# A change to a kernel

A Trainium2 kernel in raw Bass. Each change is traced through the code before it is run; then its result is given, and at the end why.

## The inputs

The reference program's inputs, by name, type and shape:

~~~text
x: float32 [6250, 128]
src: int32 [106250]
dst: int32 [106250]
edge_attr_20: float32 [106250, 20]
edge_weight: float32 [106250]
L0_gnn_phi_w1: float32 [3, 256, 256]
L0_gnn_phi_b1: float32 [3, 256]
L0_gnn_phi_w2: float32 [3, 256, 128]
L0_gnn_phi_b2: float32 [3, 128]
L0_gnn_psi_w1: float32 [3, 128, 256]
L0_gnn_psi_b1: float32 [3, 256]
L0_gnn_psi_w2: float32 [3, 256, 128]
L0_gnn_psi_b2: float32 [3, 128]
L0_gnn_proj_w: float32 [128, 128]
L0_gnn_proj_b: float32 [128]
L1_gnn_W_in2f: float32 [128, 128]
L1_gnn_W_f1: float32 [20, 128]
L1_gnn_b_f1: float32 [128]
L1_gnn_W_f2: float32 [128, 128]
L1_gnn_b_f2: float32 [128]
L1_gnn_W_o1: float32 [128, 128]
L1_gnn_b_o1: float32 [128]
L1_gnn_W_o2: float32 [128, 128]
L1_gnn_b_o2: float32 [128]
~~~

## The kernel

This version passes the check below. Parts that the changes do not touch are left out, as marked.

~~~python
import numpy as np
import concourse.bass as bass
from concourse import mybir
from contextlib import ExitStack
F32 = mybir.dt.float32
BF16 = mybir.dt.bfloat16
I32 = mybir.dt.int32
ALU = mybir.AluOpType
ACT = mybir.ActivationFunctionType
P = 128
NODES, EDGES, D, H, RBF, LAYERS = 6250, 106250, 128, 256, 20, 3
TILES = 4
GROUP = TILES * P
UNROLL = 4
GROUPS = -(-EDGES // (GROUP * UNROLL)) * UNROLL
AHEAD = 4
TABLE = (GROUPS + AHEAD) * TILES
WIN = 42
WIN3 = 3 * WIN
CHUNK = 512
CHUNKS = -(-NODES // CHUNK)
NPAD = CHUNK * CHUNKS
CT = CHUNK // P
NB = -(-NODES // P)
STEP = 8
STEPS = GROUPS * TILES // STEP
SORTED = -(-(GROUPS * TILES + NB) // (TILES * UNROLL)) * TILES * UNROLL
TAIL = SORTED - GROUPS * TILES
SPARE = SORTED + NB
ROW = D + 1
LOG2 = float(np.log(2.0))
EPS = 1e-5
FULL_TILES, REST = NODES // P, NODES % P
def build(nc, xT, xN, src, dst, rcut, fT, phi_w1, phi_b1, phi_w2, phi_b2, psi_w1, psi_b1, psi_w2,
          psi_b2, psi_b2_last, proj_w, proj_b, w_in2f, w_f1, b_f1, w_f2, b_f2, w_o1, b_o1, w_o2, b_o2, out):
    ctx = ExitStack()
    with ctx:
        def sb(name, shape, dt=F32):
            return ctx.enter_context(nc.sbuf_tensor(name, shape, dt))
        def ps(name, shape, dt=F32):
            return ctx.enter_context(nc.psum_tensor(name, shape, dt))
        def sem(name):
            return ctx.enter_context(nc.semaphore(name))
        B_d = [nc.dram_tensor(f"B_table{l}", [NPAD, H], F32, kind="Internal").ap() for l in range(LAYERS)]
        A3_d = [nc.dram_tensor(f"A_table{l}", [NPAD * 3, H], BF16, kind="Internal").ap() for l in range(LAYERS)]
        hf3_d = nc.dram_tensor("filter_table", [NPAD * 3, D], BF16, kind="Internal").ap()
        sorted_d = nc.dram_tensor("sorted_messages", [(SPARE + NB) * P, ROW], F32, kind="Internal").ap()
        w1 = sb("w1", [P, LAYERS, 2 * H])
        w2 = sb("w2", [P, LAYERS, 2, D])
        v1 = sb("v1", [P, LAYERS, H])
        v2 = sb("v2", [P, LAYERS, 2, D])
        b1_bc = sb("b1_bc", [P, LAYERS, H])
        b2_col = sb("b2_col", [P, LAYERS])
        c1_col = sb("c1_col", [P, LAYERS, 2])
        c2_col = sb("c2_col", [P, LAYERS])
        c2_bc = sb("c2_bc", [P, D])
        pw = sb("pw", [P, D])
        pb_col = sb("pb_col", [P, 1])
        win2f = sb("win2f", [P, D])
        wf1 = sb("wf1", [RBF, D])
        wf2 = sb("wf2", [P, D])
        wo1 = sb("wo1", [P, D])
        wo2 = sb("wo2", [P, D])
        bf1_col = sb("bf1_col", [P, 1])
        bo1_col = sb("bo1_col", [P, 1])
        bo2_bc = sb("bo2_bc", [P, D])
        bf2_row = sb("bf2_row", [P, D])
        first_row = sb("first_row", [P, P])
        ones = sb("ones", [P, P])
        ident_b = sb("ident_b", [P, P], BF16)
        ident = sb("ident", [P, P])
        iota3 = sb("iota3", [P, WIN3], BF16)
        iota1 = sb("iota1", [P, WIN])
        src_t = sb("src_t", [P, TABLE], I32)
        dst_f = sb("dst_f", [P, TABLE])
        base_i = sb("base_i", [1, GROUPS + AHEAD], I32)
        iota_b = sb("iota_b", [P, NB])
        below = sb("below", [P, P], BF16)
        not_below = sb("not_below", [P, P], BF16)
        idx = sb("idx", [P, UNROLL * TILES], I32)
        G = sb("G", [P, UNROLL, TILES * H])
        A3 = sb("A3", [WIN3, UNROLL, H], BF16)
        hot3 = sb("hot3", [P, 2, TILES, WIN3], BF16)
        hotT = sb("hotT", [WIN3, 2, GROUP], BF16)
        hot = sb("hot", [P, UNROLL, TILES, WIN])
        M = sb("M", [P, 2, TILES * H])
        agg = sb("agg", [P, 3, NPAD])
        inv = sb("inv", [P, NPAD])
        hT = sb("hT", [P, NPAD])
        st4 = sb("st4", [P, CT, 6])
        stats = sb("stats", [P, CHUNKS * CT, 6])
        mean = sb("mean", [P, CHUNKS * CT])
        zeros = sb("zeros", [P, 1])
        veps = sb("veps", [P, CHUNKS * CT])
        std = sb("std", [P, CHUNKS * CT])
        rstd = sb("rstd", [P, CHUNKS * CT])
        x1 = inv[:, :].rearrange("p (t d) -> p t d", d=D)
        m_b = G[:, 0, 0:CHUNK]
        t_b = G[:, 0, CHUNK:2 * CHUNK]
        u_b = G[:, 1, :].rearrange("p (h n) -> p h n", h=2)
        r_b = G[:, 2, 0:CHUNK]
        xres = G[:, 2, CHUNK:2 * CHUNK]
        h_b = G[:, 3, 0:CHUNK]
        x_b = G[:, 3, CHUNK:2 * CHUNK]
# ... lines 105 to 114 left out
        def part(n, dt=F32):
            at = taken[0]
            taken[0] += n
            assert taken[0] <= 2 * NPAD
            words = zone[:, at:at + n]
            return words if dt == F32 else words.bitcast(dt)
        bucket_f = part(GROUPS * TILES)
        place_f = part(GROUPS * TILES)
# ... lines 123 to 144 left out
        PX = ps("PX", [P, 4, 512])
        PO = ps("PO", [P, 2, 512])
        PT = ps("PT", [P, 2, 512])
        PTb = [PT[:, s, :].bitcast(BF16) for s in range(2)]
        tab_bank = [PO, PT]
        s_w = sem("weights_in")
        s_tab = sem("edge_tables_in")
# ... lines 152 to 158 left out
        s_tr = sem("hot_transposed")
        s_hotT = sem("hotT_ready")
# ... lines 161 to 231 left out
        N_W = 24
# ... lines 233 to 235 left out
        def _(sp):
# ... lines 237 to 273 left out
            def stored(eng, n):
                for half in range(2):
                    eng.wait_ge(s_store[half], (n + 1) * CHUNKS * 32)
            def load_window(l, g, u):
                c = l * GROUPS + g
                if not (isinstance(c, int) and c < UNROLL):
                    sp.wait_ge(s_X, c - UNROLL + 1)
                b = sp.value_load(base_i[0:1, bass.ds(g, 1)], min_val=0, max_val=NODES)
                table, width = (A3_d[l], H) if l < LAYERS else (hf3_d, D)
                sp.dma_start(A3[:, u, 0:width], table[bass.ds(b * 3, WIN3), :]).then_inc(s_win[u], 16)
            with nc.allow_non_contiguous_dma(reason="rows of a table"):
# ... lines 285 to 312 left out
                def load_f(i, u):
                    g = i * UNROLL + u
                    if not (isinstance(g, int) and g < UNROLL):
                        sp.wait_ge(s_Z, g - UNROLL + 1)
                    sp.dma_start(fbuf[:, u, :], fT[:, bass.ds(g * GROUP, GROUP)]).then_inc(s_f[u], 16)
# ... lines 318 to 327 left out
                def load_rows(i, u):
                    g = i * UNROLL + u
                    if not (isinstance(g, int) and g < UNROLL):
                        sp.wait_ge(s_seg1, g - UNROLL + 1)
                    sp.dma_start(rows[:, u, :, :], sorted_d[bass.ds(g * GROUP, GROUP), :].rearrange(
                        "(t p) w -> p t w", p=P)).then_inc(s_row[u], 16)
# ... lines 334 to 349 left out
        def _(pool):
            pool.memset(bf2_row[:, :], 0.0).then_inc(s_pool0, 1)
            pool.memset(first_row[:, :], 0.0).then_inc(s_pool0, 1)
            pool.memset(ident[:, :], 0.0).then_inc(s_pool0, 1)
            pool.memset(ones[:, :], 1.0).then_inc(s_pool0, 1)
            pool.iota(iota1[:, :], pattern=[[1, WIN]], base=0, channel_multiplier=0,
                      allow_small_or_imprecise_dtypes=True).then_inc(s_pool0, 1)
            pool.iota(iota3[:, :], pattern=[[1, WIN], [0, 3]], base=0, channel_multiplier=0,
                      allow_small_or_imprecise_dtypes=True).then_inc(s_pool0, 1)
            pool.memset(zeros[:, :], 0.0).then_inc(s_pool0, 1)
            pool.iota(iota_b[:, :], pattern=[[1, NB]], base=0, channel_multiplier=0,
                      allow_small_or_imprecise_dtypes=True).then_inc(s_pool0, 1)
            pool.memset(below[:, :], 1.0).then_inc(s_pool0, 1)
            pool.memset(not_below[:, :], 1.0).then_inc(s_pool0, 1)
# ... lines 364 to 375 left out
            def third_part(n, k):
                for half in range(2):
                    q = (n * CHUNKS + k) * 2 + half
                    pool.wait_ge(s_am, q + 1)
                    pool.tensor_tensor(out=A3st[:, half, :, 2, :], in0=Ar, in1=A3st[:, half, :, 1, :],
                                       op=ALU.subtract).then_inc(s_lo, 1)
            def rows_in_out(l, i):
                for u in range(UNROLL):
                    c = l * GROUPS + i * UNROLL + u
                    if u % 2 == 0:
                        pool.wait_ge(s_idx, l * (GROUPS // 2) + i * 2 + u // 2 + (1 if l < LAYERS else 3))
                    if l < LAYERS and not (isinstance(c, int) and c < UNROLL):
                        pool.wait_ge(s_add, c - UNROLL + 1)
                    if l == LAYERS:
                        pool.wait_ge(s_prod, i * UNROLL + u + 1)
                    pool.reg_add(last_row, row_before, 1)
                    for j in range(TILES):
                        at = bass.IndirectOffsetOnAxis(ap=idx[:, u * TILES + j:u * TILES + j + 1], axis=0)
                        if l < LAYERS:
                            pool.indirect_dma_start(
                                out=G[:, u, j * H:(j + 1) * H], out_offset=None, in_=B_d[l][:, :], in_offset=at,
                                bounds_check=last_row, oob_is_err=False).then_inc(s_G[u], 16)
                        else:
                            pool.indirect_dma_start(
                                out=sorted_d[:, :], out_offset=at, in_=rows[:, u, j, :], in_offset=None,
                                bounds_check=last_row, oob_is_err=False).then_inc(s_G[u], 16)
            with pool.Fori(0, CHUNKS, 1) as k:
                third_part(0, k)
# ... lines 404 to 421 left out
            pool.iota(iota_t, pattern=[[1, SORTED]], base=0, channel_multiplier=0,
                      allow_small_or_imprecise_dtypes=True).then_inc(s_zero, 1)
            pool.memset(zero_rows, 0.0).then_inc(s_zero, 1)
            with pool.Fori(0, CHUNKS, 1) as k:
# ... lines 426 to 434 left out
        def _(act):
# ... lines 436 to 438 left out
            def copy_B(n, k):
                for half in range(2):
                    q = (n * CHUNKS + k) * 2 + half
                    act.wait_ge(s_at, 3 * q + 1)
                    if not (isinstance(q, int) and q < 2):
                        act.wait_ge(s_store[half], (n * CHUNKS + k) * 32)
                    act.activation(Bst[:, half, :, :], tab_bank[half][:, :, H:2 * H], ACT.Copy).then_inc(s_bev, 1)
            def hotT_copy(c, s):
                act.wait_ge(s_tr, c + 1)
                if not (isinstance(c, int) and c < 2):
                    act.wait_ge(s_X, c - 1)
                act.activation(hotT[:, s, :], PTb[s][0:WIN3, 0:GROUP], ACT.Copy).then_inc(s_hotT, 1)
            def edge_step(l, g, u):
                c = l * GROUPS + g
                hotT_copy(c + 1, (u + 1) % 2)
                act.wait_ge(s_add, c + 1)
                act.activation(M[:, u % 2, :], M[:, u % 2, :], ACT.Relu).then_inc(s_M, 1)
# ... lines 456 to 459 left out
            for l in range(LAYERS):
                for u in range(UNROLL):
                    edge_step(l, u, u)
                with act.Fori(1, GROUPS // UNROLL, 1) as i:
                    for u in range(UNROLL):
                        edge_step(l, i * UNROLL + u, u)
                with act.Fori(0, CHUNKS, 1) as k:
                    kk = l * CHUNKS + k
# ... lines 468 to 478 left out
            def softplus_parts(c, s):
                act.wait_ge(s_Z, c + 1)
                act.activation(a_b, PX[:, s, :], ACT.Abs, bias=bf1_col[:, 0:1]).then_inc(s_abs, 1)
                act.wait_ge(s_abs, c + 1)
                act.activation(e_b, a_b, ACT.Exp, scale=-1.0).then_inc(s_exp, 1)
                act.wait_ge(s_exp, c + 1)
                if not (isinstance(c, int) and c < 1):
                    act.wait_ge(s_sp, c)
                act.activation(l_b, e_b, ACT.Ln, bias=1.0).then_inc(s_ln, 1)
            def filter_step(i, u):
                g = i * UNROLL + u
                hotT_copy(LAYERS * GROUPS + g + 1, (u + 1) % 2)
                act.wait_ge(s_X, LAYERS * GROUPS + g + 1)
                if not (isinstance(g, int) and g < 2):
                    act.wait_ge(s_prod, g - 1)
                act.activation(xj_b[:, u % 2, :], PO[:, u % 2, :], ACT.Copy).then_inc(s_xj, 1)
                softplus_parts(g + 1, (u + 1) % 2)
            act.wait_ge(s_place, 1)
# ... lines 497 to 507 left out
                act.wait_ge(s_oa, 3 * k + 2)
                act.activation(xres, t_b, ACT.Ln, bias=1.0).then_inc(s_oa, 1)
            act.wait_ge(s_var, 2)
            act.activation(std[:, :], veps[:, :], ACT.Sqrt).then_inc(s_std, 1)
        @block.tensor
        def _(pe):
            pe.wait_ge(s_w, 16 * (N_W + 1))
            pe.wait_ge(s_pool0, 14)
            pe.wait_ge(s_c, 3)
            last = pe.matmul(PX[:, 0, 0:GROUPS + AHEAD], first_row[:, :], dst_f[:, 0:TABLE:TILES],
                             start=True, stop=True).then_inc(s_bb, 1)
            def tables(n, k):
                pe.wait_ge(s_h, n * CHUNKS + k + 1)
                for half in range(2):
                    q = (n * CHUNKS + k) * 2 + half
                    if not (isinstance(q, int) and q < 2):
                        pe.wait_ge(s_bev, q - 1)
                        pe.wait_ge(s_am, q - 1)
                    for t in range(2):
                        mm = pe.matmul(tab_bank[half][:, t, :],
                                       h_b[:, (2 * half + t) * P:(2 * half + t + 1) * P],
                                       w1[:, n, :], start=True, stop=True)
                    mm.then_inc(s_tp, 1)
            def transposes(c, s):
                pe.wait_ge(s_hot, c + 1)
                if not (isinstance(c, int) and c < 2):
                    pe.wait_ge(s_hotT, c - 1)
                for j in range(TILES):
                    mm = pe.transpose(PTb[s][0:WIN3, j * P:(j + 1) * P], hot3[:, s, j, :], ident_b[:, :])
                mm.then_inc(s_tr, 1)
            def sum_messages(l, c, s, u4):
                pe.wait_ge(s_M, c + 1)
                if not (isinstance(c, int) and c < 2):
                    pe.wait_ge(s_acc, c - 1)
                for h in range(3 if l == 0 else 2):
                    for j in range(TILES):
                        left = ones[:, :] if h == 2 else M[:, s, j * H + h * P:j * H + (h + 1) * P]
                        mm = pe.matmul(PO[:, s, h * WIN:(h + 1) * WIN], left, hot[:, u4, j, :],
                                       start=(j == 0), stop=(j == TILES - 1))
                mm.then_inc(s_seg, 1)
            def edge_step(l, i, u, first=False):
                c = l * GROUPS + i * UNROLL + u
                pe.wait_ge(s_hotT, c + 1)
                pe.wait_ge(s_win[u], (l * (GROUPS // UNROLL) + i + 1) * 16)
                if not (isinstance(c, int) and c < 2):
                    pe.wait_ge(s_add, c - 1)
                for j in range(TILES):
                    mm = pe.matmul(PX[:, 2 * (u % 2) + j // 2, (j % 2) * H:(j % 2 + 1) * H],
                                   hotT[:, u % 2, j * P:(j + 1) * P], A3[:, u, :], start=True, stop=True)
                mm.then_inc(s_X, 1)
                transposes(c + 1, (u + 1) % 2)
                if not first:
                    sum_messages(l, c - 1, (u - 1) % 2, (u - 1) % UNROLL)
            pe.wait_ge(s_c, 6)
            tables(0, 0)
            with pe.Fori(1, CHUNKS, 1) as k:
                tables(0, k)
            pe.wait_ge(s_bev, 2 * CHUNKS)
            pe.wait_ge(s_am, 2 * CHUNKS)
            transposes(0, 0)
            for l in range(LAYERS):
                for u in range(UNROLL):
                    edge_step(l, 0, u, first=u == 0)
                with pe.Fori(1, GROUPS // UNROLL, 1) as i:
                    for u in range(UNROLL):
                        edge_step(l, i, u)
                sum_messages(l, (l + 1) * GROUPS - 1, 1, UNROLL - 1)
                pe.wait_ge(s_acc, (l + 1) * GROUPS)
                pe.wait_ge(s_hotT, (l + 1) * GROUPS + 1)
                with pe.Fori(0, CHUNKS, 1) as k:
                    kk = l * CHUNKS + k
                    for h in range(2):
# ... lines 580 to 582 left out
                    for h in range(2):
                        mm = pe.matmul(PX[:, 1 + h, :], v1[:, l, h * P:(h + 1) * P], m_b, start=True, stop=True)
                    mm.then_inc(s_u, 1)
                    if l == 0:
                        pe.matmul(PX[:, 0, :], pw[:, :], hT[:, chunk(k)], start=True, stop=True)
                    pe.wait_ge(s_ur, 2 * kk + 2)
                    if l < LAYERS - 1:
# ... lines 590 to 592 left out
                        tables(l + 1, k)
                    else:
                        for t in range(CT):
                            for h in range(2):
# ... lines 597 to 603 left out
            with pe.Fori(0, CHUNKS, 1) as k:
# ... lines 605 to 609 left out
                for t in range(CT):
                    mm = pe.matmul(PX[:, 1, t * D:(t + 1) * D], m_b[:, t * P:(t + 1) * P], win2f[:, :],
                                   start=True, stop=True)
                mm.then_inc(s_hf, 1)
            def hidden(g, s, u4, step):
                pe.wait_ge(s_f[u4], (step + 1) * 16)
                if not (isinstance(g, int) and g < 2):
                    pe.wait_ge(s_abs, g - 1)
                    pe.wait_ge(s_q, g - 1)
                pe.matmul(PX[:, s, :], wf1[:, :], fbuf[:, u4, :], start=True, stop=True).then_inc(s_Z, 1)
            pe.wait_ge(s_hs, 3 * CHUNKS)
            pe.wait_ge(s_cnt, NB)
            pe.matmul(PX[:, 0, 0:NB], ones[:, :], many, start=True, stop=True).then_inc(s_tot, 1)
            pe.wait_ge(s_start, 1)
            pe.matmul(PX[:, 1, 0:NB], first_row[:, :], starts, start=True, stop=True, skip_group_check=True)
            pe.matmul(PX[0:NB, 2, 0:1], ends_last, first_row[:, 0:1], start=True, stop=True).then_inc(s_run, 1)
            pe.wait_ge(s_mask, 1)
            for n in range(2):
                mm = pe.matmul(PX[:, 2 + n, 0:SORTED // 2], ones[0:NB, :],
                               M[0:NB, 0, n * (SORTED // 2):(n + 1) * (SORTED // 2)], start=True, stop=True)
            mm.then_inc(s_tb, 1)
            def sort_step(n, s):
                pe.wait_ge(s_ob, n + 1)
                for t in range(STEP):
                    mm = pe.matmul(PX[:, 1, 0:NB], below[:, :], one_bucket[:, s, t, :],
                                   start=False, stop=True, skip_group_check=True)
                mm.then_inc(s_pre, 1)
                pe.wait_ge(s_ps, n + 1)
                for t in range(STEP):
                    mm = pe.matmul(PX[:, 1, 0:NB], not_below[:, :], one_bucket[:, s, t, :],
                                   start=False, stop=True, skip_group_check=True)
                mm.then_inc(s_cum, 1)
            with pe.Fori(0, STEPS // 2, 1) as n:
                for s in range(2):
                    sort_step(n * 2 + s, s)
            def filter_step(i, u):
                g = i * UNROLL + u
                c = LAYERS * GROUPS + g
                if u == UNROLL - 1:
                    hidden(g + 1, 0, 0, i + 1)
                else:
                    hidden(g + 1, (u + 1) % 2, u + 1, i)
                pe.wait_ge(s_hotT, c + 1)
                pe.wait_ge(s_win[u], (LAYERS * (GROUPS // UNROLL) + i + 1) * 16)
                if not (isinstance(g, int) and g < 2):
                    pe.wait_ge(s_xj, g - 1)
                    pe.wait_ge(s_prod, g - 1)
                for j in range(TILES):
                    mm = pe.matmul(PO[:, u % 2, j * D:(j + 1) * D], hotT[:, u % 2, j * P:(j + 1) * P],
                                   A3[:, u, 0:D], start=True, stop=True)
                mm.then_inc(s_X, 1)
                transposes(c + 1, (u + 1) % 2)
                pe.wait_ge(s_sp, g + 1)
                pe.matmul(PX[:, 2 + u % 2, :].rearrange("p (t d) -> p t d", d=D), first_row[:, :],
                          bf2_row[:, :].unsqueeze(1).to_broadcast([P, TILES, D]),
                          start=True, stop=True, skip_group_check=True)
                for j in range(TILES):
                    mm = pe.matmul(PX[:, 2 + u % 2, j * D:(j + 1) * D], sp_b[:, u % 2, j * P:(j + 1) * P],
                                   wf2[:, :], start=False, stop=True, skip_group_check=True)
                mm.then_inc(s_Y, 1)
            hidden(0, 0, 0, 0)
# ... lines 671 to 675 left out
            pe.wait_ge(s_prod, GROUPS)
            pe.wait_ge(s_abs, GROUPS + 1)
            pe.wait_ge(s_q, GROUPS + 1)
            def sum_sorted(i, u):
                g = i * UNROLL + u
                pe.wait_ge(s_hot128, g + 1)
                if not (isinstance(g, int) and g < 2):
                    pe.wait_ge(s_acc1, (g - 1) * TILES)
                for j in range(TILES):
                    mm = pe.matmul(PX[:, u % 2, j * P:(j + 1) * P], rows[:, u, j, 0:D], hot128[:, u % 2, j, :],
                                   start=True, stop=True)
                mm.then_inc(s_seg1, 1)
            for u in range(UNROLL):
                sum_sorted(0, u)
            with pe.Fori(1, SORTED // TILES // UNROLL, 1) as i:
                for u in range(UNROLL):
                    sum_sorted(i, u)
            pe.wait_ge(s_acc1, SORTED)
            with pe.Fori(0, CHUNKS, 1) as k:
                pe.matmul(PX[:, 0, :], wo1[:, :], agg[:, 0, chunk(k)], start=True, stop=True).then_inc(s_o1, 1)
                pe.wait_ge(s_osp, k + 1)
                for t in range(CT):
                    mm = pe.matmul(PX[:, 3, t * D:(t + 1) * D], sp_b[:, 0, t * P:(t + 1) * P], wo2[:, :],
                                   start=True, stop=True)
                mm.then_inc(s_o2, 1)
                pe.wait_ge(s_y2, k + 1)
        @block.vector
        def _(dve):
            dve.wait_ge(s_w, 16 * (N_W + 1))
            dve.wait_ge(s_tab, 48)
            dve.wait_ge(s_pool0, 14)
            dve.tensor_copy(dst_f[:, :], G[:, 0, 0:TABLE].bitcast(I32)).then_inc(s_c, 1)
            dve.tensor_tensor(out=w1[:, :, 0:H], in0=w1[:, :, 0:H], in1=w1[:, :, H:2 * H],
                              op=ALU.subtract).then_inc(s_c, 1)
            dve.tensor_copy(ident_b[:, :], ident[:, :]).then_inc(s_c, 1)
            dve.tensor_copy(idx[:, :], src_t[:, 0:UNROLL * TILES]).then_inc(s_idx, 2)
            dve.wait_ge(s_bb, 1)
            bases = PX[:, 0, 0:GROUPS + AHEAD]
            dve.tensor_copy(base_i[:, :], bases[0:1, :]).then_inc(s_c, 1)
            dve.tensor_copy(G[:, 1, 0:GROUPS + AHEAD], bases).then_inc(s_c, 1)
            dve.wait_ge(s_c, 5)
            by_tile = dst_f[:, :].rearrange("p (g j) -> p g j", j=TILES)
            dve.tensor_tensor(out=by_tile, in0=by_tile,
                              in1=G[:, 1, 0:GROUPS + AHEAD].unsqueeze(2).to_broadcast([P, GROUPS + AHEAD, TILES]),
                              op=ALU.subtract).then_inc(s_c, 1)
            dve.wait_ge(s_c, 6)
            def split_A(n, k):
                for half in range(2):
                    tt = n * CHUNKS + k
                    q = tt * 2 + half
                    dve.wait_ge(s_tp, q + 1)
                    dve.tensor_tensor(out=Af, in0=tab_bank[half][:, :, 0:H],
                                      in1=b1_bc[:, n:n + 1, :].to_broadcast([P, 2, H]), op=ALU.add).then_inc(s_at, 1)
                    if not (isinstance(q, int) and q < 2):
                        dve.wait_ge(s_store[half], tt * 32)
                    dve.wait_ge(s_at, q * 3 + 1)
                    dve.tensor_copy(A3st[:, half, :, 0, :], Af).then_inc(s_at, 1)
                    dve.wait_ge(s_at, q * 3 + 2)
                    if not (isinstance(q, int) and q < 1):
                        dve.wait_ge(s_lo, q)
                    dve.tensor_tensor(out=Ar, in0=Af, in1=A3st[:, half, :, 0, :], op=ALU.subtract).then_inc(s_at, 1)
                    dve.wait_ge(s_at, q * 3 + 3)
                    dve.tensor_copy(A3st[:, half, :, 1, :], Ar).then_inc(s_am, 1)
            def build_hot(c, g, s, u4, sums=True):
                if not (isinstance(c, int) and c < 2):
                    dve.wait_ge(s_tr, c - 1)
                if sums and not (isinstance(c, int) and c < UNROLL):
                    dve.wait_ge(s_seg, c - UNROLL + 1)
                for j in range(TILES):
                    col = dst_f[:, bass.ds(g * TILES + j, 1)]
                    if sums:
                        dve.tensor_scalar(hot[:, u4, j, :], iota1[:, :], col, None, ALU.is_equal)
                    last = dve.tensor_scalar(hot3[:, s, j, :], iota3[:, :], col, None, ALU.is_equal)
                last.then_inc(s_hot, 1)
            def accumulate(l, c, g, s):
                dve.wait_ge(s_seg, c + 1)
                if not (isinstance(c, int) and c < 1):
                    dve.wait_ge(s_acc, c)
                n = 3 if l == 0 else 2
                b = dve.value_load(base_i[0:1, bass.ds(g, 1)], min_val=0, max_val=NODES)
                window = agg[:, 0:n, bass.ds(b, WIN)]
                dve.tensor_tensor(out=window, in0=window,
                                  in1=PO[:, s, 0:n * WIN].rearrange("p (h w) -> p h w", w=WIN),
                                  op=ALU.add).then_inc(s_acc, 1)
            def stage(g, u):
                dve.tensor_copy(idx[:, (u - 1) * TILES:(u + 1) * TILES],
                                src_t[:, bass.ds((g - 1 + UNROLL) * TILES, 2 * TILES)]).then_inc(s_idx, 1)
            def edge_step(l, i, u, first=False):
                g = i * UNROLL + u
                c = l * GROUPS + g
                build_hot(c + 1, g + 1, (u + 1) % 2, (u + 1) % UNROLL)
                dve.wait_ge(s_G[u], (l * (GROUPS // UNROLL) + i + 1) * TILES * 16)
                dve.wait_ge(s_X, c + 1)
                if not (isinstance(c, int) and c < 2):
                    dve.wait_ge(s_seg, c - 1)
                dve.tensor_tensor(out=M[:, u % 2, :],
                                  in0=PX[:, 2 * (u % 2):2 * (u % 2) + 2, :].rearrange("p b f -> p (b f)"),
                                  in1=G[:, u, :], op=ALU.add).then_inc(s_add, 1)
                if u % 2:
                    stage(g, u)
                if not first:
                    accumulate(l, c - 1, g - 1, (u - 1) % 2)
            def statistics(k, n):
                for t in range(CT):
                    last = dve.bn_stats(st4[:, t, :], y_b[:, t * D:(t + 1) * D])
                last.then_inc(s_bn, 1)
                dve.wait_ge(s_bn, 2 * n + 1)
                dve.tensor_copy(stats[:, bass.ds(k * CT, CT), :], st4[:, :, :])
                dve.tensor_copy(inv[:, chunk(k)], y_b).then_inc(s_bn, 1)
                dve.wait_ge(s_bn, 2 * n + 2)
            def inverse_std(n):
                me, se, mo, so = (stats[:, :, i] for i in (1, 2, 4, 5))
                b = 9 * n
                dve.tensor_tensor(out=mean[:, :], in0=me, in1=mo, op=ALU.add).then_inc(s_nt, 1)
                dve.tensor_tensor(out=veps[:, :], in0=se, in1=so, op=ALU.add).then_inc(s_nt, 1)
                dve.tensor_tensor(out=rstd[:, :], in0=me, in1=mo, op=ALU.subtract).then_inc(s_nt, 1)
                dve.wait_ge(s_nt, b + 3)
                dve.tensor_scalar(mean[:, :], mean[:, :], 0.5, None, ALU.mult)
                dve.tensor_scalar(veps[:, :], veps[:, :], 1.0 / D, EPS, ALU.mult, ALU.add)
                dve.scalar_tensor_tensor(out=std[:, :], in0=rstd[:, :], scalar=0.25, in1=rstd[:, :],
                                         op0=ALU.mult, op1=ALU.mult).then_inc(s_nt, 1)
                dve.wait_ge(s_nt, b + 4)
                dve.tensor_tensor(out=veps[:, :], in0=veps[:, :], in1=std[:, :], op=ALU.add).then_inc(s_var, 1)
                dve.wait_ge(s_var, n + 1)
                dve.wait_ge(s_std, n + 1)
                dve.reciprocal(rstd[:, :], std[:, :]).then_inc(s_nt, 1)
                dve.wait_ge(s_nt, b + 5)
                dve.tensor_tensor(out=rstd[:, :], in0=rstd[:, :], in1=veps[:, :], op=ALU.mult).then_inc(s_nt, 1)
                dve.wait_ge(s_nt, b + 6)
                dve.tensor_tensor(out=rstd[:, :], in0=rstd[:, :], in1=std[:, :], op=ALU.add).then_inc(s_nt, 1)
                dve.wait_ge(s_nt, b + 7)
                dve.tensor_scalar(rstd[:, :], rstd[:, :], 0.5, None, ALU.mult).then_inc(s_nt, 1)
                dve.wait_ge(s_nt, b + 8)
                dve.reciprocal(rstd[:, :], rstd[:, :]).then_inc(s_nt, 1)
                dve.wait_ge(s_nt, b + 9)
            def normalise(k, tiles):
                for t in range(tiles):
                    row = inv[:, bass.ds((k * CT + t) * D, D)]
                    last = dve.tensor_scalar(row, row, mean[:, bass.ds(k * CT + t, 1)],
                                             rstd[:, bass.ds(k * CT + t, 1)], ALU.subtract, ALU.mult)
                return last
            dve.tensor_copy(h_b, hT[:, 0:CHUNK]).then_inc(s_h, 1)
            split_A(0, 0)
            with dve.Fori(1, CHUNKS, 1) as k:
                dve.wait_ge(s_tp, 2 * k)
                dve.tensor_copy(h_b, hT[:, chunk(k)]).then_inc(s_h, 1)
                split_A(0, k)
            build_hot(0, 0, 0, 0)
            for l in range(LAYERS):
                dve.wait_ge(s_zero, 1 + 2 * l * CHUNKS)
                for half in range(2):
                    dve.wait_ge(s_store[half], (l + 1) * CHUNKS * 32)
                for u in range(UNROLL):
                    edge_step(l, 0, u, first=u == 0)
                with dve.Fori(1, GROUPS // UNROLL, 1) as i:
                    for u in range(UNROLL):
                        edge_step(l, i, u)
                accumulate(l, (l + 1) * GROUPS - 1, GROUPS - 1, 1)
                if l == 0:
                    dve.wait_ge(s_acc, GROUPS)
                    dve.tensor_scalar(inv[:, :], agg[:, 2, :], 1.0, None, ALU.max).then_inc(s_t, 1)
                    dve.wait_ge(s_t, 1)
                    dve.reciprocal(inv[:, :], inv[:, :]).then_inc(s_t, 1)
                    dve.wait_ge(s_t, 2)
                with dve.Fori(0, CHUNKS, 1) as k:
                    kk = l * CHUNKS + k
                    st = 2 + 2 * kk
                    dve.wait_ge(s_z, kk + 1)
                    dve.scalar_tensor_tensor(out=t_b, in0=agg[:, 2, chunk(k)], scalar=b2_col[:, l:l + 1],
                                             in1=PX[:, 0, :], op0=ALU.mult, op1=ALU.add).then_inc(s_t, 1)
                    dve.wait_ge(s_t, st + 1)
                    dve.tensor_tensor(out=m_b, in0=t_b, in1=inv[:, chunk(k)], op=ALU.mult).then_inc(s_m, 1)
                    dve.wait_ge(s_v, kk + 1)
                    if l < LAYERS - 1:
                        dve.tensor_scalar(r_b, PX[:, 3, :], c2_col[:, l:l + 1], 0.0, ALU.add, ALU.max).then_inc(s_t, 1)
                        dve.wait_ge(s_t, st + 2)
                        if l == 0:
                            dve.scalar_tensor_tensor(out=h_b, in0=PX[:, 0, :], scalar=pb_col[:, 0:1],
                                                     in1=r_b, op0=ALU.add, op1=ALU.add).then_inc(s_h, 1)
                        else:
                            dve.wait_ge(s_keep, CHUNKS)
                            dve.tensor_tensor(out=h_b, in0=hT[:, chunk(k)], in1=r_b,
                                              op=ALU.add).then_inc(s_h, 1)
                        split_A(l + 1, k)
                    else:
                        dve.wait_ge(s_xres, 16 * (k + 1))
                        yb = r_b.rearrange("p (t d) -> p t d", d=D)
                        dve.tensor_tensor(out=yb, in0=PX[:, 3, :].rearrange("p (t d) -> p t d", d=D),
                                          in1=c2_bc[:, :].unsqueeze(1).to_broadcast([P, CT, D]),
                                          op=ALU.add).then_inc(s_t, 1)
                        dve.wait_ge(s_t, st + 2)
                        dve.tensor_tensor(out=y_b.rearrange("p (t d) -> p t d", d=D), in0=yb, in1=xres.rearrange("p (t d) -> p t d", d=D),
# ... lines 868 to 883 left out
            def shifted_softplus(c, s):
                dve.wait_ge(s_abs, c + 1)
                if not (isinstance(c, int) and c < 1):
                    dve.wait_ge(s_sp, c)
                dve.tensor_scalar(q_b, PX[:, s, :], bf1_col[:, 0:1], 0.0, ALU.add, ALU.max).then_inc(s_q, 1)
                dve.wait_ge(s_q, c + 1)
                dve.wait_ge(s_ln, c + 1)
                if not (isinstance(c, int) and c < 2):
                    dve.wait_ge(s_Y, c - 1)
                dve.scalar_tensor_tensor(out=sp_b[:, s, :], in0=q_b, scalar=-LOG2, in1=l_b,
                                         op0=ALU.add, op1=ALU.add).then_inc(s_sp, 1)
            steps = [0]
            def after(ins):
                steps[0] += 1
                ins.then_inc(s_rt, 1)
                dve.wait_ge(s_rt, steps[0])
# ... lines 900 to 951 left out
            def build_buckets(n, s):
                if not (isinstance(n, int) and n < 2):
                    dve.wait_ge(s_cum, n - 1)
                dve.tensor_tensor(
                    out=one_bucket[:, s, :, :],
                    in0=bucket_f[:, bass.ds(n * STEP, STEP)].unsqueeze(2).to_broadcast([P, STEP, NB]),
                    in1=iota_b[:, :].unsqueeze(1).to_broadcast([P, STEP, NB]),
                    op=ALU.is_equal).then_inc(s_ob, 1)
            def pick_places(n, s, more=True):
                dve.wait_ge(s_pre, n + 1)
                if not (isinstance(n, int) and n < 1):
                    dve.wait_ge(s_pick, n)
                dve.tensor_tensor(out=picked, in0=one_bucket[:, s, :, :],
                                  in1=PX[:, 1, 0:NB].unsqueeze(1).to_broadcast([P, STEP, NB]),
                                  op=ALU.mult).then_inc(s_ps, 1)
                dve.wait_ge(s_ps, n + 1)
                if more:
                    build_buckets(n + 1, 1 - s)
                dve.tensor_reduce(out=place_f[:, bass.ds(n * STEP, STEP)], in_=picked, axis=mybir.AxisListType.X,
                                  op=ALU.add).then_inc(s_pick, 1)
            build_buckets(0, 0)
            pick_places(0, 0)
            pick_places(1, 1)
            with dve.Fori(1, STEPS // 2 - 1, 1) as n:
                for s in range(2):
                    pick_places(n * 2 + s, s)
            pick_places(STEPS - 2, 0)
            pick_places(STEPS - 1, 1, more=False)
            dve.wait_ge(s_pick, STEPS)
            dve.wait_ge(s_cum, STEPS)
            dve.tensor_tensor(out=place_i, in0=place_f, in1=earlier, op=ALU.add).then_inc(s_place, 1)
            def filter_step(i, u):
                g = i * UNROLL + u
                c = LAYERS * GROUPS + g
                landed = (LAYERS * (GROUPS // UNROLL) + i) * TILES * 16
                if u % 2 == 0:
                    dve.wait_ge(s_G[u], landed)
                    dve.wait_ge(s_G[u + 1], landed)
                    dve.tensor_copy(idx[:, u * TILES:(u + 2) * TILES],
                                    place_i[:, bass.ds(g * TILES, 2 * TILES)]).then_inc(s_idx, 1)
                build_hot(c + 1, g + 1, (u + 1) % 2, 0, sums=False)
                dve.wait_ge(s_xj, g + 1)
                dve.wait_ge(s_Y, g + 1)
                for j in range(TILES):
                    t = bass.ds(g * TILES + j, 1)
                    dve.scalar_tensor_tensor(out=rows[:, u, j, 0:D], in0=xj_b[:, u % 2, j * D:(j + 1) * D],
                                             scalar=rcut_t[:, t], in1=PX[:, 2 + u % 2, j * D:(j + 1) * D],
                                             op0=ALU.mult, op1=ALU.mult)
                dve.tensor_copy(rows[:, u, :, D], loc_f[:, bass.ds(g * TILES, TILES)]).then_inc(s_prod, 1)
                shifted_softplus(g + 1, (u + 1) % 2)
            dve.wait_ge(s_rcut, 16)
            dve.wait_ge(s_place, 1)
            shifted_softplus(0, 0)
            for u in range(UNROLL):
                filter_step(0, u)
            with dve.Fori(1, GROUPS // UNROLL, 1) as i:
                for u in range(UNROLL):
                    filter_step(i, u)
            def sorted_step(i, u, first=False):
                g = i * UNROLL + u
                dve.wait_ge(s_row[u], 16 * (i + 1))
                if not (isinstance(g, int) and g < 2):
                    dve.wait_ge(s_seg1, g - 1)
                for j in range(TILES):
                    last = dve.tensor_scalar(hot128[:, u % 2, j, :], iota_t[:, 0:P], rows[:, u, j, D:ROW], None,
                                             ALU.is_equal)
                last.then_inc(s_hot128, 1)
                if not first:
                    add_sorted(g - 1, (u - 1) % 2)
            def add_sorted(g, s):
                dve.wait_ge(s_seg1, g + 1)
                for j in range(TILES):
                    t = g * TILES + j
                    if not (isinstance(t, int) and t < 1):
                        dve.wait_ge(s_acc1, t)
                    b = dve.value_load(node_base[0:1, bass.ds(t, 1)], min_val=0, max_val=NB * P)
                    window = agg[:, 0, bass.ds(b, P)]
                    dve.tensor_tensor(out=window, in0=window, in1=PX[:, s, j * P:(j + 1) * P],
                                      op=ALU.add).then_inc(s_acc1, 1)
            for u in range(UNROLL):
                sorted_step(0, u, first=u == 0)
            with dve.Fori(1, SORTED // TILES // UNROLL, 1) as i:
                for u in range(UNROLL):
                    sorted_step(i, u)
            add_sorted(SORTED // TILES - 1, 1)
# ... lines 1037 to 1055 left out
def kernel(**inputs):
# ... lines 1057 to 1061 left out
    def edge_table(v, pad):
        whole = _np.full(GROUPS * GROUP, pad, v.dtype)
        whole[:EDGES] = v
        t = whole.reshape(GROUPS * TILES, P).T
        return _np.ascontiguousarray(_np.concatenate([t, t[:, :AHEAD * TILES]], axis=1))
# ... lines 1067 to 1085 left out
    }
    nc = _bacc.Bacc("TRN2", target_bir_lowering=False, num_devices=1)
    arrays, args = {}, {}
    for name, v in laid.items():
        arrays[f"in_{name}"] = v
        args[name] = nc.dram_tensor(f"in_{name}", v.shape, _mybir.dt.from_np(v.dtype), kind="ExternalInput").ap()
    args["out"] = nc.dram_tensor("out_0", (NODES, D), _mybir.dt.float32, kind="ExternalOutput").ap()
# ... lines 1093 to 1096 left out
~~~

## The check

Each version is built for the chip and then run in the instruction-level simulator with its race detector on. The run must end, and the outputs must be finite and agree with the reference within bounds. A version can fail by a data race, a semaphore race, a deadlock, NaN or inf, wrong values, a read of memory that it has not written, or a refusal by the build. The simulator fills memory that was never written with NaN and refuses most reads of bytes that still belong to an earlier tile.

## Change 1, to the kernel above

~~~diff
--- before.py
+++ after.py
@@ -67,6 +67,7 @@
         bf2_row = sb("bf2_row", [P, D])
         first_row = sb("first_row", [P, P])
         ones = sb("ones", [P, P])
+        ones_b = sb("ones_b", [P, P], BF16)
         ident_b = sb("ident_b", [P, P], BF16)
         ident = sb("ident", [P, P])
         iota3 = sb("iota3", [P, WIN3], BF16)
@@ -539,10 +540,15 @@
                 pe.wait_ge(s_M, c + 1)
                 if not (isinstance(c, int) and c < 2):
                     pe.wait_ge(s_acc, c - 1)
-                for h in range(3 if l == 0 else 2):
+                for h in range(2):
                     for j in range(TILES):
-                        left = ones[:, :] if h == 2 else M[:, s, j * H + h * P:j * H + (h + 1) * P]
-                        mm = pe.matmul(PO[:, s, h * WIN:(h + 1) * WIN], left, hot[:, u4, j, :],
+                        mm = pe.matmul(PO[:, s, h * WIN:(h + 1) * WIN],
+                                       M[:, s, j * H + h * P:j * H + (h + 1) * P], hot[:, u4, j, :],
+                                       start=(j == 0), stop=(j == TILES - 1))
+                if l == 0:
+                    for j in range(TILES):
+                        mm = pe.matmul(PO[:, s, 2 * WIN:3 * WIN], ones_b[:, :],
+                                       hot[:, u4, j, :].bitcast(BF16)[:, 1::2],
                                        start=(j == 0), stop=(j == TILES - 1))
                 mm.then_inc(s_seg, 1)
             def edge_step(l, i, u, first=False):
@@ -707,6 +713,7 @@
             dve.tensor_copy(dst_f[:, :], G[:, 0, 0:TABLE].bitcast(I32)).then_inc(s_c, 1)
             dve.tensor_tensor(out=w1[:, :, 0:H], in0=w1[:, :, 0:H], in1=w1[:, :, H:2 * H],
                               op=ALU.subtract).then_inc(s_c, 1)
+            dve.tensor_copy(ones_b[:, :], ones[:, :])
             dve.tensor_copy(ident_b[:, :], ident[:, :]).then_inc(s_c, 1)
             dve.tensor_copy(idx[:, :], src_t[:, 0:UNROLL * TILES]).then_inc(s_idx, 2)
             dve.wait_ge(s_bb, 1)
@@ -760,10 +767,9 @@
             def stage(g, u):
                 dve.tensor_copy(idx[:, (u - 1) * TILES:(u + 1) * TILES],
                                 src_t[:, bass.ds((g - 1 + UNROLL) * TILES, 2 * TILES)]).then_inc(s_idx, 1)
-            def edge_step(l, i, u, first=False):
+            def edge_step(l, i, u, behind=True):
                 g = i * UNROLL + u
                 c = l * GROUPS + g
-                build_hot(c + 1, g + 1, (u + 1) % 2, (u + 1) % UNROLL)
                 dve.wait_ge(s_G[u], (l * (GROUPS // UNROLL) + i + 1) * TILES * 16)
                 dve.wait_ge(s_X, c + 1)
                 if not (isinstance(c, int) and c < 2):
@@ -771,10 +777,11 @@
                 dve.tensor_tensor(out=M[:, u % 2, :],
                                   in0=PX[:, 2 * (u % 2):2 * (u % 2) + 2, :].rearrange("p b f -> p (b f)"),
                                   in1=G[:, u, :], op=ALU.add).then_inc(s_add, 1)
+                if behind:
+                    accumulate(l, c - 2, g - 2, u % 2)
+                build_hot(c + 2, g + 2, u % 2, (u + 2) % UNROLL)
                 if u % 2:
                     stage(g, u)
-                if not first:
-                    accumulate(l, c - 1, g - 1, (u - 1) % 2)
             def statistics(k, n):
                 for t in range(CT):
                     last = dve.bn_stats(st4[:, t, :], y_b[:, t * D:(t + 1) * D])
@@ -821,16 +828,18 @@
                 dve.tensor_copy(h_b, hT[:, chunk(k)]).then_inc(s_h, 1)
                 split_A(0, k)
             build_hot(0, 0, 0, 0)
+            build_hot(1, 1, 1, 1)
             for l in range(LAYERS):
                 dve.wait_ge(s_zero, 1 + 2 * l * CHUNKS)
                 for half in range(2):
                     dve.wait_ge(s_store[half], (l + 1) * CHUNKS * 32)
                 for u in range(UNROLL):
-                    edge_step(l, 0, u, first=u == 0)
+                    edge_step(l, 0, u, behind=u >= 2)
                 with dve.Fori(1, GROUPS // UNROLL, 1) as i:
                     for u in range(UNROLL):
                         edge_step(l, i, u)
-                accumulate(l, (l + 1) * GROUPS - 1, GROUPS - 1, 1)
+                for n in (2, 1):
+                    accumulate(l, (l + 1) * GROUPS - n, GROUPS - n, n % 2)
                 if l == 0:
                     dve.wait_ge(s_acc, GROUPS)
                     dve.tensor_scalar(inv[:, :], agg[:, 2, :], 1.0, None, ALU.max).then_inc(s_t, 1)
~~~

### Trace

1. Hunks in order.
 - SBUF gains `ones_b` [P, P] BF16, 256 bytes per partition.
 - PE `sum_messages`: `h` runs over 2. The third, layer-0 group uses `ones_b` with `hot[:, u4, j, :].bitcast(BF16)[:, 1::2]` and writes `PO[:, s, 2*WIN:3*WIN]`.
 - DVE set-up: a copy `ones` to `ones_b`, with no increment.
 - DVE `edge_step`: the build of c + 1 at the top goes. After the add come `accumulate(l, c - 2, g - 2, u % 2)` and `build_hot(c + 2, g + 2, u % 2, (u + 2) % UNROLL)`; `stage` follows. Touched: `hot`, `hot3`, `s_hot`, `s_acc`, PO.
 - Before the layers, `build_hot(1, 1, 1, 1)`. After each layer, two accumulates, for n = 2 and 1.

2. Is `ones_b` written before its first read? Its source `ones` comes from a Pool memset, and DVE waits `s_pool0` 14 first. The copy stands ahead of the `ident_b` copy in DVE order. PE's first read is in `sum_messages(0, 0, ...)`, after `pe.wait_ge(s_M, 1)`. That value follows ACT's Relu, which waits `s_add`, raised by a DVE add far behind the copy, with `dve.wait_ge(s_c, 5)` and `dve.wait_ge(s_c, 6)` between them. The Trainium skill (VectorE page) warns that a same-engine read-after-write needs a semaphore; here the reader is PE, many finished DVE instructions later. This access is covered.

3. Is the bf16 view right? One slice is 42 fp32 words, so 84 bf16 elements, of which 1::2 gives 42. fp32 1.0 is 0x3F800000; its upper half, at the odd position on a little-endian word, is 0x3F80, bf16 1.0. Zero stays zero. Both operands are bf16, the output is fp32 in PSUM, and counts of ones are exact. A start offset of 2 bytes is a multiple of the bf16 element size, which is the SBUF alignment rule. The third group's `start` clears bits in bank s only after groups 0 and 1 have received their last matmul, so no partial sum is lost.

4. Do the delayed accumulates keep PO safe? Take c = 6. DVE waits `s_X` 7 and `s_seg` 5, adds, then `accumulate(4)` waits `s_seg` 5 and `s_acc` 4, reading bank 0. PE `sum_messages(6)`, the next writer of bank 0, waits `s_acc` 5, which is exactly accumulate 4 finished. PE `sum_messages(5)` uses bank 1. The waits match.

5. Can the loop block? In edge_step c, PE raises `s_X` to c + 1 before `transposes(c + 1)`, which needs `s_hot` c + 2; group c + 1 was built by DVE in step c - 1. Then `sum_messages(c - 1)` needs `s_M` c and `s_acc` c - 2; accumulate c - 3 ran in DVE step c - 1. At the layer end, the sum of the last group needs `s_acc` of last - 1, given by accumulate last - 2 in the last DVE step. The two trailing accumulates take slots 0 and 1, correct since GROUPS is a multiple of 4. No cycle appears in the edge layers.

6. Do the builds overwrite live buffers inside the layers? `build_hot(c + 2)` waits `s_tr` c + 1, so transpose c has left `hot3` slot c % 2. It waits `s_seg` c - 1, so the sum of c - 2 has left `hot` slot (c + 2) % 4. The column index reaches g + 2 = GROUPS + 1, inside the AHEAD = 4 extra groups, and those repeat the first groups. Layer 1 therefore starts with its groups 0 and 1 built, and its step 0 builds group 2. This handover closes.

7. What happens at the handover to the filter phase, whose code the diff leaves alone? Write T for LAYERS * GROUPS. Before the change, the last edge step (c = T - 1) built T, leaving `s_hot` = T + 1. Filter step 0 built T + 1 through `build_hot(c + 1, g + 1, (u + 1) % 2, 0, sums=False)`, leaving T + 2. Now step T - 2 builds T and step T - 1 builds T + 1, without any guard for the last layer. So `s_hot` already stands at T + 2 when the filter phase begins.
 The printed DVE filter_step 0 then calls `build_hot(T + 1, 1, 1, 0, sums=False)` again: `hot3` slot 1 is written a second time, and `s_hot` becomes T + 3.

8. Is that second write ordered with PE's read? In PE filter_step 0, `transposes(T + 1, 1)` waits `s_hot` >= T + 2, satisfied by the early build, and `s_hotT` >= T. It reads `hot3[:, 1, j, :]`. On the other side, the DVE rewrite waits only `s_tr` >= T, meaning transpose T - 1 has finished. Could another wait put the rewrite first? PE reaches that transpose after `hidden(1, ...)`, `s_hotT` T + 1, the window load and the `PO` matmuls. None of those depends on DVE's filter_step 0 build: `hidden(0)` and `hidden(1)` skip their `s_abs`/`s_q` waits because g < 2, and hotT of T comes from ACT after transpose T. Could the rewrite wait for the transpose instead? DVE reaches it after `shifted_softplus(0, 0)`, the `s_G` waits and the idx copy, none of which requires transpose T + 1. Nothing orders the DVE write and the PE read, so this is a data race. The bytes written are equal here, so the values may survive this first overlap.

9. Does it go on? Filter step 1 builds T + 2 into slot 0 and waits `s_tr` T + 1. PE `transposes(T + 2, 0)` waits `s_hot` T + 3, already reached by the redundant build of step 0. So PE may read slot 0 while it still holds group 0, or while DVE writes group 2. Every later filter step has the same surplus of one: a middle step g lets the transpose of T + g + 1 pass on the build of T + g. Wrong filter rows could follow on some schedules, but the unordered accesses come first and exist on every trip.

10. Remaining places. Lines 868 to 883 and 671 to 675 are left out; the printed filter loop is enough for steps 7 to 9. The growth of 256 bytes per partition is small. `stage` still runs after the add that follows `s_G[u]`, so its idx columns have been consumed by their gathers.

11. Weighing: the edge layers and the bf16 count hold. The filter phase keeps its one-ahead build while the edge phase hands over two groups, leaving `s_hot` one ahead. A race between DVE writing and PE reading `hot3` is expected to be flagged first, at filter step 0. Wrong values are a second consequence, behind it.

Verdict before the run: it fails with a data race (chance of passing: 4 in 100).

### Result

The version failed with a data race.

~~~text
RaceCondition: Single-core race (core 0)
WRITE(hot3) without proper synchronization with prior op READ(hot3) which is PE instruction #13082, but this WRITE is only synchronized with PE instructions through #13076.
Prior Instruction I-3015 :  PE Matmult wait:S[hotT_ready]>=624 out=[dt.bfloat16@PT_set+1024:[[2048, 126], [1, 128]]] in=[dt.bfloat16@ident_b_set:[[128, 128], [1, 128]], dt.bfloat16@hot3_set+504:[[1008, 128], [1, 126]]] start_tensor_calc=True stop_tensor_calc=True is_transpose=True tile_size=(128, 128) tile_position=(0, 0) 
Current Instruction I-5292 : DVE TensorScalarPtr wait:S[hot_transposed]>=624 out=[dt.bfloat16@hot3_set+504:[[1008, 128], [1, 126]]] in=[dt.bfloat16@iota3_set:[[126, 128], [1, 126]], dt.float32@dst_f_set+4:[[848, 128], [1, 1]]] op0=AluOpType.is_equal reverse0=False op1=AluOpType.bypass reverse1=False apply_transpose=False is_tensor_scalar_addr=False is_scalar_tensor_tensor=False is_tensor_tensor_scan=False negate_second_output=False 
~~~

## Trying a fix

Steps 7 and 8 found it. T is 624, the message's `hot_transposed` wait on DVE; its `hotT_ready` 624 belongs to PE's transpose of group 625. Offset 504 is slot 1, and `dst_f` column 4 is group 1. The filter build must move two ahead.

~~~diff
--- before.py
+++ after.py
@@ -999,5 +999,5 @@
                     dve.tensor_copy(idx[:, u * TILES:(u + 2) * TILES],
                                     place_i[:, bass.ds(g * TILES, 2 * TILES)]).then_inc(s_idx, 1)
-                build_hot(c + 1, g + 1, (u + 1) % 2, 0, sums=False)
+                build_hot(c + 2, g + 2, u % 2, 0, sums=False)
                 dve.wait_ge(s_xj, g + 1)
                 dve.wait_ge(s_Y, g + 1)
~~~

Filter step g now builds T + g + 2 after `s_tr` T + g + 1, so the slot's transpose has finished and `s_hot` counts each group once. PE finished that transpose before the `s_Y` that step g - 1 awaited, so no cycle appears. The last column group is GROUPS + 1, inside AHEAD. Slot 1 must survive the sort, whose buffers are partly left out; the layer sums' values are also still unchecked. Both risks look small. Chance of passing: 88 in 100.

The patched version passed the check.

The run found no race and its outputs were within bounds; that each group is built once is counted from the code. The patched version was not run on a chip. It cures the fault and keeps the change whole. The last build, of T + GROUPS + 1, is never transposed. "The filter build must move two ahead" is too strong: omitting the last layer's final build would also restore the count. The `s_Y` argument starts at g = 1; for g = 0, PE's last edge step raised `s_tr`.

## Why change 1 failed

The deciding rule comes from the code's semaphore counts; the Trainium skill's overview page says that engines run unsynchronized except through semaphores. Before the change, the last edge step left `s_hot` at T + 1, so `transposes(T + 1, 1)` had to wait for filter step 0's build. A chip is exposed too (not run): the first rewrite stores equal bytes, but later transposes may read a stale or half-written group.

The trace in hindsight. Step 7 decided it, with the surplus in `s_hot`, and step 8 found the unordered pair. The result settles step 8's question of order: no wait places the DVE rewrite after the PE read. Step 9's second consequence, transposes passing on the build of the group before, was not reached by the failing run. The patched version lacks it: transpose T + g + 2 needs `s_hot` T + g + 3, first reached by the build in filter step g. Step 10 notes left-out lines, but the finding rests on printed ones.

To carry over. When a producer loop is changed to run one group further ahead, recount its semaphore and slot at the handover to the next phase that shares the buffer, and check that the phase does not build a group already built.
